# A change to a kernel

A Trainium2 kernel in raw Bass. Each change is traced through the code before it is run; then its result is given, and at the end why.

## The kernel

This version passes the check below. Parts that the changes do not touch are left out, as marked.

~~~python
from contextlib import ExitStack
import concourse.bass as bass
from concourse import mybir
F32 = mybir.dt.float32
BF16 = mybir.dt.bfloat16
I32 = mybir.dt.int32
ALU = mybir.AluOpType
ACT = mybir.ActivationFunctionType
AX_X = mybir.AxisListType.X
# ... lines 10 to 23 stand in the diff
def after(eng, sem, count):
    if isinstance(count, int) and count <= 0:
        return
    eng.wait_ge(sem, count)
def ticks(eng, total, unroll, lag, emit):
    whole = total // unroll
    for t in range(unroll):
        emit(0, t)
    with eng.Fori(1, whole) as i:
        for u in range(unroll):
            emit(i, u)
    for t in range(whole * unroll, total + lag):
        emit(t // unroll, t % unroll)
def live(i, u, unroll, lag, total):
    return not isinstance(i, int) or 0 <= unroll * i + u - lag < total
def build(nc, x, src, dst, w0, b0, w1, att_src, att_dst, bias, out):
# ... lines 40 to 45 stand in the diff
    NP = NC * P
    G = E // GE + NB
    G = cdiv(G, U) * U
# ... lines 49 to 56 stand in the diff
    def step_rows(t, s):
        return t[bass.ds(s * (STEP * P), STEP * P), :].rearrange("(q p) f -> p q f", p=P)
    with ExitStack() as ctx:
        def sb(name, shape, dt=F32, to=ctx):
            return to.enter_context(nc.sbuf_tensor(name, shape, dt))
        def psum(name, shape, dt=F32, to=ctx):
            return to.enter_context(nc.psum_tensor(name, shape, dt))
        def sem(name):
            return ctx.enter_context(nc.semaphore(name))
        def sems(name, n):
            return [sem(f"{name}{k}") for k in range(n)]
        iota_row = sb("iota_row", [P, P])
        iota_bf = sb("iota_bf", [P, P], BF16)
        iota_part = sb("iota_part", [P, 1])
        trash = sb("trash", [P, 1])
        ident = sb("ident", [P, P])
        before = sb("before", [P, P])
        upto = sb("upto", [P, P])
        ones = sb("ones", [P, P])
# ... lines 76 to 80 left out
        node3 = sb("node3", [P, NC, 3])
        s_load = sems("s_load_", 2)
        s_iota = sem("s_iota")
        s_const = sem("s_const")
        s_cast = sem("s_cast")
        s_edges_out = sem("s_edges_out")
        s_zero = sem("s_zero")
        s_zero_out = sem("s_zero_out")
        s_bits = sem("s_bits")
        s_split = sem("s_split")
# ... lines 91 to 105 stand in the diff
            zeros = sb("zeros", [P, 25 * D], F32, ph)
            ps_hist = psum("ps_hist", [P, NB], F32, ph)
            with nc.Block() as block:
                @block.sync
# ... lines 110 to 121 stand in the diff
                    rows = NP + P
                    chunk = 25 * P
                    n = 0
                    for k in range(COPIES):
                        for r in range(0, rows, chunk):
                            m = min(chunk, rows - r)
# ... lines 128 to 138 left out
                def _(dve):
                    dve.wait_ge(s_iota, 3)
                    nc.vector.tensor_copy(iota_row[:, :], int_row[:, :]).then_inc(s_const, 1)
                    nc.vector.tensor_copy(iota_bf[:, :], int_row[:, :]).then_inc(s_const, 1)
                    nc.vector.tensor_copy(iota_part[:, :], int_part[:, :]).then_inc(s_const, 1)
                    nc.vector.tensor_copy(block_base[:, :], int_base[:, :]).then_inc(s_const, 1)
                    nc.vector.memset(ones[:, :], 1.0).then_inc(s_const, 1)
# ... lines 146 to 176 stand in the diff
                def _(pe):
                    def count(i, u):
                        b = HB * i + u
# ... lines 180 to 186 stand in the diff
                        last.then_inc(s_counted, 1)
                    for t in range(HB):
                        count(0, t)
                    with pe.Fori(1, BATCHES // HB - 1) as i:
                        for u in range(HB):
# ... lines 192 to 212 left out
        GW = 512
        GPARTS = cdiv(G, GW)
        edge_tab = sb("edge_tab", [P, 4 * G])
# ... lines 216 to 218 left out
        with ExitStack() as ph:
# ... lines 220 to 235 left out
            with nc.Block() as block:
# ... lines 237 to 240 left out
                def _(sp):
# ... lines 242 to 244 left out
                    def load(i, u):
# ... lines 246 to 254 left out
                        else:
                            sp.dma_start(xs[:, u, :, :], step_rows(x, s)).then_inc(s_x[u], 16)
                    ticks(sp, STEPS, 2, 0, load)
                @block.tensor
                def _(pe):
                    pe.matmul(ps_cnt[0:NB, 0:1], hist[:, 0:NB], ones[:, 0:1], start=True, stop=True).then_inc(s_cnt, 1)
# ... lines 261 to 270 left out
                    def step(i, u):
                        s = 2 * i + u
                        if live(i, u, 2, 0, STEPS):
                            last = isinstance(i, int) and s == STEPS - 1
                            pe.wait_ge(s_x[u], 16 * (i + 1) + (16 if last and TAIL // P else 0))
# ... lines 276 to 291 left out
                def _(act):
                    act.wait_ge(s_deg, 1)
                    nc.scalar.activation(root[:, :], dis[:, :], ACT.Sqrt).then_inc(s_sqrt, 1)
                    def copy(i, u):
                        s = 2 * i + u
                        act.wait_ge(s_xt, s + 1)
                        after(act, s_xw, s - 1)
                        nc.scalar.copy(xT[:, u, :], ps_xt[u][:, :]).then_inc(s_xtc, 1)
                    ticks(act, STEPS, 2, 0, copy)
                @block.vector
                def _(dve):
                    nc.vector.tensor_scalar(dis[:, :], hist[:, :], 1.0, None, ALU.add).then_inc(s_deg, 1)
                    dve.wait_ge(s_cnt, 1)
# ... lines 305 to 321 stand in the diff
                    nc.vector.tensor_scalar(past[0:NB, :], gf[0:NB, :], ng[0:NB, 3:4], None,
                                            ALU.is_ge).then_inc(s_past, 1)
                    nc.vector.tensor_scalar(edge_base[0:1, :], gf[0:1, :], float(GE), None,
                                            ALU.mult).then_inc(s_past, 1)
                    dve.wait_ge(s_past, 2)
                    for c in range(GPARTS):
                        w = min(GW, G - c * GW)
                        at = slice(c * GW, c * GW + w)
                        dve.wait_ge(s_tab, 2 * c + 1)
                        nc.vector.tensor_copy(group_block[0:1, at], ps_tab[0:1, 0:w]).then_inc(s_tabc, 1)
                        dve.wait_ge(s_tab, 2 * c + 2)
                        nc.vector.tensor_tensor(edge_base[0:1, at], edge_base[0:1, at], ps_tab[0:1, 0:w],
                                                ALU.add).then_inc(s_tabc, 1)
# ... lines 335 to 341 left out
                    def scale(i, u):
                        s = 2 * i + u
                        dve.wait_ge(s_xw, s + 1)
                        nc.vector.tensor_tensor(xb[:, u, :, :], ps_xw[u][:, :, :],
                                                b0_bc[:, None, :].broadcast_to([P, STEP, D]), ALU.add).then_inc(s_xb, 1)
                        dve.wait_ge(s_xb, s + 1)
                        nc.vector.tensor_tensor(
                            y[:, bass.ds(s * (STEP * P), STEP * P)].rearrange("p (q f) -> p q f", f=D), xb[:, u, :, :],
                            dis[:, bass.ds(s * STEP, STEP)].unsqueeze(2).broadcast_to([P, STEP, D]),
                            ALU.mult).then_inc(s_y, 1)
# ... lines 352 to 357 left out
                    for t in range(LAST // 2 * 2 - 2, LAST - 1):
                        scale(t // 2, t % 2)
                    dve.wait_ge(s_xt, LAST - 1)
                    nc.vector.memset(xs[:, LAST % 2, :, :], 0.0).then_inc(s_xpad, 1)
                    for t in range(LAST - 1, STEPS):
                        scale(t // 2, t % 2)
        s_row = sems("s_row_", U)
# ... lines 365 to 371 stand in the diff
        s_mixc = sem("s_mixc")
        s_msg = sem("s_msg")
        s_msgc = sem("s_msgc")
        s_saved = sem("s_saved")
        s_scat = sems("s_scat_", COPIES)
        H = U // 2
# ... lines 378 to 393 stand in the diff
            with nc.Block() as block:
                @block.sync
                def _(sp):
                    def load(i, u):
# ... lines 398 to 421 stand in the diff
                            pe.wait_ge(s_oh, 2 * CHUNKS * t)
                            after(pe, s_mixc, t - 2)
                            for j in range(CHUNKS):
                                m = pe.matmul(ps_mix[v][:, j * P:(j + 1) * P], oh[:, v, j, :], same[:, v, j, :],
                                              start=True, stop=True)
                            m.then_inc(s_mix, 1)
                        if live(i, u, U, 2, G):
# ... lines 429 to 431 left out
                            after(pe, s_msgc, t - 3)
                            for j in range(CHUNKS):
                                m = pe.matmul(ps_msg[v][:, j, :], mix[:, v, j * P:(j + 1) * P],
                                              y[:, bass.ds(b * P, P)], start=True, stop=True)
                            m.then_inc(s_msg, 1)
# ... lines 437 to 473 stand in the diff
                    def tick(i, u):
                        t = U * i + u
                        if live(i, u, U, 0, G):
# ... lines 477 to 498 stand in the diff
                            k = (CHUNKS * u + j) % COPIES
                            after(pool, s_scat[k], 16 * at_pair(i, u))
                            pool.nop(nofuse=True)
                            pool.indirect_dma_start(sums[k], bass.IndirectOffsetOnAxis(idx[:, v, j:j + 1], 0),
                                                    msg[:, v, j, :], None, compute_op=ALU.add).then_inc(s_scat[k], 16)
                    ticks(pool, G, U, 0, tick)
                    for k in range(COPIES):
                        pool.wait_ge(s_scat[k], 16 * (G * CHUNKS // COPIES))
# ... lines 507 to 511 left out
        s_wcat = sem("s_wcat")
# ... lines 513 to 523 left out
        s_node = sem("s_node")
# ... lines 525 to 527 left out
        with ExitStack() as ph:
# ... lines 529 to 531 left out
            wcat = sb("wcat", [P, D + 2], F32, ph)
# ... lines 533 to 542 left out
            hxs = sb("hxs", [P, 2, STEP, HX], F32, ph)
            ps_t = [psum(f"ps_t{k}", [P, STEP * P], F32, ph) for k in range(2)]
            ps_h = [psum(f"ps_h{k}", [P, 2, 512], F32, ph) for k in range(2)]
            with nc.Block() as block:
# ... lines 547 to 571 left out
                def _(act):
                    act.wait_ge(s_wt, 1)
                    nc.scalar.copy(w1t[:, :], ps_t[0][:, 0:D]).then_inc(s_wtc, 1)
                    def step(i, u):
                        s = 2 * i + u
                        if live(i, u, 2, 0, STEPS):
                            act.wait_ge(s_ag, STEP * (s + 1))
                            nc.scalar.activation(rt[:, u, :], mv[:, u, :, 1], ACT.Sqrt, bias=eps[:, 0:1]).then_inc(s_rt, 1)
                        if live(i, u, 2, 1, STEPS):
# ... lines 581 to 583 left out
                            nc.scalar.copy(x1T[:, v, :], ps_t[v][:, :]).then_inc(s_x1tc, 1)
                            act.wait_ge(s_h, s)
                            if not isinstance(i, int) or s - 1 >= 2:
                                act.wait_ge(s_out1[v], 32 * (i if u else i - 1) if not isinstance(i, int)
                                            else 32 * ((s - 1) // 2))
                                after(act, s_hx1, s - 2)
                            nc.scalar.copy(hxs[:, v, :, :].rearrange("p (a q) f -> p a (q f)", a=2),
                                           ps_h[v][:, :, 0:2 * HX]).then_inc(s_hxc, 1)
                            act.wait_ge(s_hx1, s)
                            act.dma_start(step_rows(hx, s - 1), hxs[:, v, :, :]).then_inc(s_out1[v], 16)
                            act.dma_start(step_rows(x1_dram, s - 1), x1[:, v, :, :]).then_inc(s_out1[v], 16)
                    ticks(act, STEPS, 2, 1, step)
                    act.wait_ge(s_out1[0], 32 * cdiv(STEPS, 2))
                    act.wait_ge(s_out1[1], 32 * (STEPS // 2))
                @block.tensor
                def _(pe):
                    pe.wait_ge(s_wl[0], 16)
                    pe.transpose(ps_t[0][:, 0:D], w1_sb[:, :], ident[:, :]).then_inc(s_wt, 1)
# ... lines 602 to 604 left out
                    pe.matmul(ps_h[0][:, 0, 0:2], w1t[:, :], att[:, :], start=True, stop=True).then_inc(s_wa, 1)
                    pe.wait_ge(s_wcat, 2)
                    def step(i, u):
# ... lines 608 to 614 left out
                        if live(i, u, 2, 1, STEPS):
# ... lines 616 to 619 left out
                            for q in range(STEP):
                                m = pe.matmul(ps_h[v][:, q // 2, q % 2 * HX:q % 2 * HX + HX],
                                              x1T[:, v, q * P:(q + 1) * P], wcat[:, :], start=True, stop=True)
                            m.then_inc(s_h, 1)
                    ticks(pe, STEPS, 2, 1, step)
                @block.vector
                def _(dve):
                    nc.vector.memset(eps[:, :], EPS)
# ... lines 628 to 638 stand in the diff
                        nc.vector.tensor_copy(
                            acc[:, bass.ds(s * (STEP * (P + 1)), STEP * (P + 1))].rearrange("p (q f) -> p q f", f=P + 1),
                            hxs[:, v, :, 0:D + 1]).then_inc(s_node, 1)
                    def step(i, u):
                        s = 2 * i + u
                        if live(i, u, 2, 0, STEPS):
# ... lines 645 to 649 left out
                            nc.vector.tensor_tensor(r0, cs[:, u, 0, :], cs[:, u, 1, :], ALU.add).then_inc(s_sum, 1)
                            nc.vector.tensor_tensor(r1, cs[:, u, 2, :], cs[:, u, 3, :], ALU.add).then_inc(s_sum, 1)
                            dve.wait_ge(s_sum, 3 * s + 2)
                            nc.vector.tensor_tensor(r0, r0, r1, ALU.add).then_inc(s_sum, 1)
                            dve.wait_ge(s_sum, 3 * s + 3)
                            nc.vector.tensor_tensor(r1, r0, y[:, bass.ds(s * (STEP * P), STEP * P)],
                                                    ALU.add).then_inc(s_res, 1)
                            dve.wait_ge(s_res, 3 * s + 1)
                            nc.vector.tensor_tensor(r0q, r1q, dis[:, bass.ds(s * STEP, STEP)].unsqueeze(2).broadcast_to(
                                [P, STEP, D]), ALU.mult).then_inc(s_res, 1)
                            dve.wait_ge(s_res, 3 * s + 2)
                            nc.vector.tensor_tensor(r1, r0, xs[:, u, :], ALU.add).then_inc(s_res, 1)
# ... lines 662 to 675 left out
                            for q in range(STEP):
                                nc.vector.tensor_scalar(x1[:, u, q, :], r1q[:, q, :], mv[:, u, q, 0:1], ri[:, u, q:q + 1],
                                                        ALU.subtract, ALU.mult).then_inc(s_x1n, 1)
# ... lines 679 to 682 left out
                    with dve.Fori(1, (STEPS - 1) // 2) as i:
                        for u in range(2):
                            step(i, u)
                    nc.vector.memset(xs[:, (STEPS - 1) % 2, :], 0.0).then_inc(s_pad0, 1)
# ... lines 687 to 712 stand in the diff
        s_acc = sem("s_acc")
# ... lines 714 to 728 stand in the diff
                @block.gpsimd
                def _(pool):
                    def tick(i, u):
                        t = U * i + u
# ... lines 733 to 741 left out
                def _(act):
                    def tick(i, u):
                        t = U * i + u
                        if live(i, u, U, 0, G):
                            v = u % 2
                            act.wait_ge(s_mask, CHUNKS * (t + 1))
# ... lines 748 to 770 stand in the diff
                def _(pe):
                    def tick(i, u):
# ... lines 773 to 803 stand in the diff
                            for j in range(CHUNKS):
# ... lines 805 to 851 stand in the diff
                    ticks(dve, G, U, LA, tick)
        s_bias = sem("s_bias")
        s_rd = sem("s_rd")
        s_xin = sems("s_xin_", 2)
# ... lines 856 to 862 left out
        with ExitStack() as ph:
# ... lines 864 to 873 left out
            with nc.Block() as block:
                @block.sync
                def _(sp):
                    sp.dma_start(bias_bc[:, :], bias.rearrange("(o f) -> o f", o=1).broadcast_to([P, D])
                                 ).then_inc(s_bias, 16)
                    def load(i, u):
                        s = 2 * i + u
                        after(sp, s_o, 3 * (s - 1))
                        sp.dma_start(xs[:, u, :, :], step_rows(x1_dram, s)).then_inc(s_xin[u], 16)
                    ticks(sp, STEPS, 2, 0, load)
                @block.scalar
                def _(act):
                    def root(i, u):
                        s = 2 * i + u
                        act.wait_ge(s_oa, STEP * (s + 1))
                        nc.scalar.activation(rt[:, u, :], mv[:, u, :, 1], ACT.Sqrt, bias=eps[:, 0:1]).then_inc(s_ort, 1)
# ... lines 890 to 900 left out
                    act.wait_ge(s_store[1], 16 * (STEPS // 2))
# ... lines 902 to 956 left out
~~~

## The check

Each version is built for the chip and then run in the instruction-level simulator with its race detector on. The run must end, and the outputs must be finite and agree with the reference within bounds. A version can fail by a data race, a semaphore race, a deadlock, NaN or inf, wrong values, a read of memory that it has not written, or a refusal by the build. The simulator fills memory that was never written with NaN and refuses most reads of bytes that still belong to an earlier tile.

## Change 1, to the kernel above

~~~diff
--- before.py
+++ after.py
@@ -10,14 +10,15 @@
 P = 128
 CHUNKS = 2
 GE = CHUNKS * P
-U = 6
+U = 8
 COPIES = 4
 STEP = 4
-MASKED = -1e36
+MASKED = 1e36
 SLOPE = 0.2
 EPS = 1e-5
-HT = 5
-HB = 5
+TINY = 2.0 ** -12
+HT = 4
+HB = 4
 HX = P + 2
 def cdiv(a, b):
     return -(-a // b)
@@ -40,6 +41,7 @@
     N, D = x.shape
     E = src.shape[0]
     ET = E // P
+    ETP = cdiv(ET, HT * HB) * HT * HB
     NB = cdiv(N, P)
     STEPS = cdiv(NB + 1, STEP)
     NC = STEPS * STEP
@@ -49,8 +51,7 @@
     EP = E + GE
     TAIL = N - (STEPS - 1) * STEP * P
     assert D == P and E % P == 0 and NB < P and 0 < TAIL < STEP * P
-    assert (ET // HT) % HB == 0 and ET % HT == 0
-    edges = nc.dram_tensor("edges", (EP, 2), F32, kind="Internal").ap()
+    edges = nc.dram_tensor("edges", (2, EP, 2), BF16, kind="Internal").ap()
     sums = [nc.dram_tensor(f"sums{k}", (NP + P, D), F32, kind="Internal").ap() for k in range(COPIES)]
     hx = nc.dram_tensor("hx", (NP, HX), F32, kind="Internal").ap()
     x1_dram = nc.dram_tensor("x1_dram", (NP, D), F32, kind="Internal").ap()
@@ -91,15 +92,17 @@
         s_onehot = sem("s_onehot")
         s_counted = sem("s_counted")
         s_hist = sem("s_hist")
-        BATCHES = ET // HT
+        BATCHES = ETP // HT
         with ExitStack() as ph:
             src_i = sb("src_i", [P, ET], I32, ph)
             dst_i = sb("dst_i", [P, ET], I32, ph)
-            bits = sb("bits", [P, 2, ET], I32, ph)
-            lohi = sb("lohi", [P, 2, ET], F32, ph)
-            pairs = sb("pairs", [P, ET, 2], F32, ph)
-            pad_pairs = sb("pad_pairs", [1, GE, 2], F32, ph)
-            onehots = sb("onehots", [P, HB, HT, P + NB], BF16, ph)
+            bits = sb("bits", [P, 3, ET], I32, ph)
+            lohi = sb("lohi", [P, 2, ETP], BF16, ph)
+            parts = sb("parts", [P, 2, ET, 2], BF16, ph)
+            pad_parts = sb("pad_parts", [1, 2, GE, 2], BF16, ph)
+            iota_rep = sb("iota_rep", [P, P, HT], BF16, ph)
+            onehots = sb("onehots", [P, HB, P + NB, HT], BF16, ph)
+            earlier = sb("earlier", [P, P], F32, ph)
             int_row = sb("int_row", [P, P], I32, ph)
             int_part = sb("int_part", [P, 1], I32, ph)
             int_base = sb("int_base", [P, NC], I32, ph)
@@ -110,12 +113,13 @@
                 def _(sp):
                     sp.dma_start(dst_i[:, :], dst.rearrange("(p t) -> p t", p=P)).then_inc(s_load[0], 16)
                     sp.dma_start(src_i[:, :], src.rearrange("(p t) -> p t", p=P)).then_inc(s_load[1], 16)
-                    sp.wait_ge(s_cast, 4)
-                    sp.dma_start(edges[0:E, :].rearrange("(p t) c -> p (t c)", p=P),
-                                 pairs[:, :, :].rearrange("p t c -> p (t c)")).then_inc(s_edges_out, 16)
-                    sp.dma_start(edges[E:EP, :].rearrange("(o t) c -> o (t c)", o=1),
-                                 pad_pairs[:, :, :].rearrange("p t c -> p (t c)")).then_inc(s_edges_out, 16)
-                    sp.wait_ge(s_edges_out, 32)
+                    sp.wait_ge(s_cast, 8)
+                    for k in range(2):
+                        sp.dma_start(edges[k, 0:E, :].rearrange("(p t) c -> p (t c)", p=P),
+                                     parts[:, k, :, :].rearrange("p t c -> p (t c)")).then_inc(s_edges_out, 16)
+                        sp.dma_start(edges[k, E:EP, :].rearrange("(o t) c -> o (t c)", o=1),
+                                     pad_parts[:, k, :, :].rearrange("p t c -> p (t c)")).then_inc(s_edges_out, 16)
+                    sp.wait_ge(s_edges_out, 64)
                 @block.scalar
                 def _(act):
                     act.wait_ge(s_zero, 1)
@@ -146,31 +150,46 @@
                     nc.vector.memset(hist[:, :], 0.0).then_inc(s_const, 1)
                     dve.wait_ge(s_const, 6)
                     nc.vector.tensor_scalar(trash[:, :], iota_part[:, :], float(NP), None, ALU.add).then_inc(s_const, 1)
-                    for tile, op in ((ident, ALU.is_equal), (before, ALU.is_lt), (upto, ALU.is_ge)):
+                    for tile, op in ((ident, ALU.is_equal), (earlier, ALU.is_lt), (upto, ALU.is_ge)):
                         nc.vector.tensor_scalar(tile[:, :], iota_row[:, :], iota_part[:, 0:1], None, op).then_inc(s_const, 1)
+                    dve.wait_ge(s_const, 10)
+                    nc.vector.tensor_scalar(before[:, :], earlier[:, :], TINY, 1.0, ALU.mult, ALU.add).then_inc(s_const, 1)
+                    nc.vector.tensor_copy(iota_rep[:, :, :], iota_row[:, :].unsqueeze(2).broadcast_to([P, P, HT])
+                                          ).then_inc(s_const, 1)
                     dve.wait_ge(s_load[0], 16)
                     nc.vector.tensor_scalar(bits[:, 0, :], dst_i[:, :], P - 1, None, ALU.bitwise_and).then_inc(s_bits, 1)
                     nc.vector.tensor_scalar(bits[:, 1, :], dst_i[:, :], P.bit_length() - 1, None,
                                             ALU.arith_shift_right).then_inc(s_bits, 1)
+                    nc.vector.memset(lohi[:, :, ET:ETP], float(P)).then_inc(s_split, 1)
                     dve.wait_ge(s_bits, 2)
-                    nc.vector.tensor_copy(lohi[:, :, :], bits[:, :, :]).then_inc(s_split, 1)
-                    nc.vector.tensor_copy(pairs[:, :, 1], dst_i[:, :]).then_inc(s_cast, 1)
-                    dve.wait_ge(s_load[1], 16)
-                    nc.vector.tensor_copy(pairs[:, :, 0], src_i[:, :]).then_inc(s_cast, 1)
-                    nc.vector.memset(pad_pairs[:, :, 0], float(N)).then_inc(s_cast, 1)
-                    nc.vector.memset(pad_pairs[:, :, 1], float(2 * NP)).then_inc(s_cast, 1)
-                    dve.wait_ge(s_split, 1)
+                    nc.vector.tensor_copy(lohi[:, :, 0:ET], bits[:, 0:2, :]).then_inc(s_split, 1)
+                    dve.wait_ge(s_const, 12)
+                    dve.wait_ge(s_split, 2)
                     def onehot(i, u):
                         b = HB * i + u
                         after(dve, s_counted, b - HB + 1)
-                        for j in range(HT):
-                            t = b * HT + j
-                            nc.vector.tensor_scalar(onehots[:, u, j, 0:P], iota_bf[:, :], lohi[:, 0, bass.ds(t, 1)],
-                                                    None, ALU.is_equal)
-                            last = nc.vector.tensor_scalar(onehots[:, u, j, P:P + NB], iota_bf[:, 0:NB],
-                                                           lohi[:, 1, bass.ds(t, 1)], None, ALU.is_equal)
+                        for k, at, n in ((0, 0, P), (1, P, NB)):
+                            last = nc.vector.tensor_tensor(
+                                onehots[:, u, at:at + n, :], iota_rep[:, 0:n, :],
+                                lohi[:, k, None, bass.ds(b * HT, HT)].broadcast_to([P, n, HT]), ALU.is_equal)
                         last.then_inc(s_onehot, 1)
                     ticks(dve, BATCHES, HB, 0, onehot)
+                    high = ~(P - 1)
+                    dve.wait_ge(s_load[1], 16)
+                    nc.vector.tensor_scalar(bits[:, 1, :], dst_i[:, :], high, None, ALU.bitwise_and).then_inc(s_bits, 1)
+                    nc.vector.tensor_scalar(bits[:, 2, :], src_i[:, :], high, None, ALU.bitwise_and).then_inc(s_bits, 1)
+                    dve.wait_ge(s_bits, 4)
+                    nc.vector.tensor_copy(parts[:, 0, :, 1], bits[:, 1, :]).then_inc(s_cast, 1)
+                    nc.vector.tensor_copy(parts[:, 1, :, 1], bits[:, 0, :]).then_inc(s_cast, 1)
+                    nc.vector.tensor_copy(parts[:, 0, :, 0], bits[:, 2, :]).then_inc(s_cast, 1)
+                    dve.wait_ge(s_cast, 3)
+                    nc.vector.tensor_scalar(bits[:, 0, :], src_i[:, :], P - 1, None, ALU.bitwise_and).then_inc(s_bits, 1)
+                    dve.wait_ge(s_bits, 5)
+                    nc.vector.tensor_copy(parts[:, 1, :, 0], bits[:, 0, :]).then_inc(s_cast, 1)
+                    nc.vector.memset(pad_parts[:, 0, :, 0], float(N // P * P)).then_inc(s_cast, 1)
+                    nc.vector.memset(pad_parts[:, 1, :, 0], float(N % P)).then_inc(s_cast, 1)
+                    nc.vector.memset(pad_parts[:, 0, :, 1], float(2 * NP)).then_inc(s_cast, 1)
+                    nc.vector.memset(pad_parts[:, 1, :, 1], 0.0).then_inc(s_cast, 1)
                     dve.wait_ge(s_counted, BATCHES)
                     nc.vector.tensor_copy(hist[:, 0:NB], ps_hist[:, :]).then_inc(s_hist, 1)
                 @block.tensor
@@ -180,7 +199,7 @@
                         pe.wait_ge(s_onehot, b + 1)
                         for j in range(HT):
                             last = nc.tensor.matmul(
-                                ps_hist[:, :], onehots[:, u, j, 0:P], onehots[:, u, j, P:P + NB],
+                                ps_hist[:, :], onehots[:, u, 0:P, j], onehots[:, u, P:P + NB, j],
                                 start=isinstance(i, int) and i == 0 and u == 0 and j == 0,
                                 stop=isinstance(i, int) and b == BATCHES - 1 and j == HT - 1,
                                 skip_group_check=True)
@@ -305,17 +324,17 @@
                     nc.vector.tensor_copy(ng[0:NB, 0:1], ps_cnt[0:NB, 0:1]).then_inc(s_ng, 1)
                     nc.vector.tensor_scalar(ng_i[0:NB, 0:1], ps_cnt[0:NB, 0:1], float(GE - 1), None,
                                             ALU.add).then_inc(s_bits, 1)
-                    dve.wait_ge(s_bits, 3)
+                    dve.wait_ge(s_bits, 6)
                     nc.vector.tensor_scalar(ng_i[0:NB, 1:2], ng_i[0:NB, 0:1], GE.bit_length() - 1, None,
                                             ALU.arith_shift_right).then_inc(s_bits, 1)
-                    dve.wait_ge(s_bits, 4)
+                    dve.wait_ge(s_bits, 7)
                     nc.vector.tensor_copy(ng[0:NB, 1:2], ng_i[0:NB, 1:2]).then_inc(s_ng, 1)
                     dve.wait_ge(s_ng, 2)
                     nc.vector.scalar_tensor_tensor(out=ng[0:NB, 2:3], in0=ng[0:NB, 1:2], scalar=-float(GE),
                                                    in1=ng[0:NB, 0:1], op0=ALU.mult, op1=ALU.add).then_inc(s_ng, 1)
                     dve.wait_ge(s_giota, 1)
                     nc.vector.tensor_copy(gf[:, :], gi[:, :]).then_inc(s_split, 1)
-                    dve.wait_ge(s_split, 2)
+                    dve.wait_ge(s_split, 3)
                     dve.wait_ge(s_incl, 1)
                     nc.vector.tensor_copy(ng[0:NB, 3:4], ps_cnt[0:NB, 1:2]).then_inc(s_ng, 1)
                     dve.wait_ge(s_ng, 4)
@@ -365,7 +384,8 @@
         s_bc = sem("s_bc")
         s_cols = sem("s_cols")
         s_oh = sem("s_oh")
-        s_dup = sem("s_dup")
+        s_ones = sem("s_ones")
+        s_whole = sem("s_whole")
         s_tg = sem("s_tg")
         s_idx = sem("s_idx")
         s_mix = sem("s_mix")
@@ -378,16 +398,17 @@
         def at_pair(i, u, lag=0):
             return H * i + (u - lag) // 2
         with ExitStack() as ph:
-            rows = sb("rows", [1, U, GE, 2], F32, ph)
-            cols = sb("cols", [P, 2, 2 * CHUNKS], F32, ph)
+            rows = sb("rows", [2, U, GE, 2], BF16, ph)
+            ones_bf = sb("ones_bf", [2, P], BF16, ph)
+            cols = sb("cols", [P, 4, 2 * CHUNKS], F32, ph)
             oh = sb("oh", [P, 2, CHUNKS, P], BF16, ph)
             same = sb("same", [P, 2, CHUNKS, P], BF16, ph)
-            junk = sb("junk", [P, 2, CHUNKS, P], BF16, ph)
             dup = sb("dup", [P, 2, CHUNKS], F32, ph)
+            dup_i = sb("dup_i", [P, 2, CHUNKS], I32, ph)
             tg = sb("tg", [P, 2, CHUNKS], F32, ph)
-            idx = sb("idx", [P, 2, CHUNKS], I32, ph)
+            idx = sb("idx", [P, 4, CHUNKS], I32, ph)
             mix = sb("mix", [P, 2, CHUNKS * P], F32, ph)
-            msg = sb("msg", [P, 2, CHUNKS, D], F32, ph)
+            msg = sb("msg", [P, 4, CHUNKS, D], F32, ph)
             ps_bc = [psum(f"ps_bc{k}", [P, 512], F32, ph) for k in range(2)]
             ps_mix = [psum(f"ps_mix{k}", [P, CHUNKS * P], F32, ph) for k in range(2)]
             ps_msg = [psum(f"ps_msg{k}", [P, CHUNKS, D], F32, ph) for k in range(2)]
@@ -398,24 +419,25 @@
                         g = U * i + u
                         first = sp.value_load(group_edge[0:1, bass.ds(g, 1)], min_val=0, max_val=E)
                         after(sp, s_bc, g - U + 1)
-                        sp.dma_start(rows[0:1, u, :, :].rearrange("o e c -> o (e c)"),
-                                     edges[bass.ds(first, GE), :].rearrange("(o e) c -> o (e c)", o=1)
+                        sp.dma_start(rows[:, u, :, :].rearrange("o e c -> o (e c)"),
+                                     edges[:, bass.ds(first, GE), :].rearrange("o e c -> o (e c)")
                                      ).then_inc(s_row[u], 16)
                     ticks(sp, G, U, 0, load)
                 @block.tensor
                 def _(pe):
+                    pe.wait_ge(s_ones, 1)
                     def tick(i, u):
                         t = U * i + u
                         if live(i, u, U, 0, G):
                             pe.wait_ge(s_row[u], 16 * (i + 1))
-                            after(pe, s_tg, t - 1)
+                            after(pe, s_oh, 2 * CHUNKS * (t - 1))
                             ps = ps_bc[u % 2]
                             for c in range(2):
                                 for j in range(CHUNKS):
                                     k = GE + CHUNKS * c + j
-                                    pe.matmul(ps[:, k:k + 1], rows[0:1, u, j * P:(j + 1) * P, c], ones[0:1, 0:1],
+                                    pe.matmul(ps[:, k:k + 1], rows[:, u, j * P:(j + 1) * P, c], ones_bf[:, 0:1],
                                               start=True, stop=True)
-                            pe.matmul(ps[:, 0:GE], ones[0:1, :], rows[0:1, u, :, 0], start=True,
+                            pe.matmul(ps[:, 0:GE], ones_bf[:, :], rows[:, u, :, 0], start=True,
                                       stop=True).then_inc(s_bc, 1)
                         if live(i, u, U, 1, G):
                             v = (u - 1) % 2
@@ -437,37 +459,37 @@
                     ticks(pe, G, U, 2, tick)
                 @block.vector
                 def _(dve):
+                    nc.vector.memset(ones_bf[:, :], 1.0).then_inc(s_ones, 1)
                     def tick(i, u):
                         t = U * i + u
-                        v = u % 2
+                        v, v4 = u % 2, u % 4
                         ps = ps_bc[v]
                         b = dve.value_load(group_block[0:1, bass.ds(t, 1)], min_val=0, max_val=NB)
+                        after(dve, s_saved, t - 3)
                         dve.wait_ge(s_bc, t + 1)
-                        after(dve, s_saved, t - 1)
-                        nc.vector.tensor_copy(cols[:, v, 0:CHUNKS], ps[:, GE:GE + CHUNKS]).then_inc(s_cols, 1)
-                        nc.vector.tensor_scalar(cols[:, v, CHUNKS:2 * CHUNKS], ps[:, GE + CHUNKS:GE + 2 * CHUNKS],
+                        nc.vector.tensor_copy(cols[:, v4, 0:CHUNKS], ps[:, GE:GE + CHUNKS]).then_inc(s_cols, 1)
+                        nc.vector.tensor_scalar(cols[:, v4, CHUNKS:2 * CHUNKS], ps[:, GE + CHUNKS:GE + 2 * CHUNKS],
                                                 block_base[:, bass.ds(b, 1)], None, ALU.subtract).then_inc(s_cols, 1)
+                        after(dve, s_mix, t - 1)
                         dve.wait_ge(s_cols, 2 * (t + 1))
-                        after(dve, s_mix, t - 1)
-                        for j in range(CHUNKS):
-                            nc.vector.tensor_scalar(same[:, v, j, :], ps[:, j * P:(j + 1) * P], cols[:, v, j:j + 1],
-                                                    None, ALU.is_equal).then_inc(s_oh, 1)
-                            nc.vector.tensor_scalar(oh[:, v, j, :], iota_bf[:, :],
-                                                    cols[:, v, CHUNKS + j:CHUNKS + j + 1], None,
-                                                    ALU.is_equal).then_inc(s_oh, 1)
                         for j in range(CHUNKS):
                             nc.vector.scalar_tensor_tensor(
-                                out=junk[:, v, j, :], in0=ps[:, j * P:(j + 1) * P], scalar=cols[:, v, j:j + 1],
+                                out=same[:, v, j, :], in0=ps[:, j * P:(j + 1) * P], scalar=cols[:, v4, j:j + 1],
                                 in1=before[:, :], op0=ALU.is_equal, op1=ALU.mult,
-                                accum_out=dup[:, v, j:j + 1]).then_inc(s_dup, 1)
-                        dve.wait_ge(s_dup, CHUNKS * (t + 1))
-                        nc.vector.tensor_scalar(tg[:, v, :], dup[:, v, :], 0.0, trash[:, 0:1], ALU.is_gt,
-                                                ALU.mult).then_inc(s_tg, 1)
+                                accum_out=dup[:, v, j:j + 1]).then_inc(s_oh, 1)
+                            nc.vector.tensor_scalar(oh[:, v, j, :], iota_bf[:, :],
+                                                    cols[:, v4, CHUNKS + j:CHUNKS + j + 1], None,
+                                                    ALU.is_equal).then_inc(s_oh, 1)
+                        dve.wait_ge(s_oh, 2 * CHUNKS * (t + 1))
+                        nc.vector.tensor_copy(dup_i[:, v, :], dup[:, v, :]).then_inc(s_whole, 1)
+                        dve.wait_ge(s_whole, t + 1)
+                        nc.vector.tensor_tensor(tg[:, v, :], dup[:, v, :], dup_i[:, v, :], ALU.not_equal).then_inc(s_tg, 1)
+                        for j in range(CHUNKS):
+                            after(dve, s_scat[(CHUNKS * u + j) % COPIES], 16 * (at_pair(i, u) - 1))
                         dve.wait_ge(s_tg, t + 1)
-                        for j in range(CHUNKS):
-                            after(dve, s_scat[(CHUNKS * u + j) % COPIES], 16 * at_pair(i, u))
-                        nc.vector.tensor_tensor(idx[:, v, :], tg[:, v, :], cols[:, v, 0:CHUNKS],
-                                                ALU.max).then_inc(s_idx, 1)
+                        nc.vector.scalar_tensor_tensor(out=idx[:, v4, :], in0=tg[:, v, :], scalar=trash[:, 0:1],
+                                                       in1=cols[:, v4, 0:CHUNKS], op0=ALU.mult,
+                                                       op1=ALU.max).then_inc(s_idx, 1)
                     ticks(dve, G, U, 0, tick)
                 @block.scalar
                 def _(act):
@@ -477,22 +499,22 @@
                             v = u % 2
                             act.wait_ge(s_cols, 2 * (t + 1))
                             act.nop(nofuse=True)
-                            nc.scalar.copy(edge_tab[:, bass.ds(4 * t, 4)], cols[:, v, :]).then_inc(s_saved, 1)
+                            nc.scalar.copy(edge_tab[:, bass.ds(4 * t, 4)], cols[:, u % 4, :]).then_inc(s_saved, 1)
                             act.wait_ge(s_mix, t + 1)
                             after(act, s_msg, t - 1)
                             nc.scalar.copy(mix[:, v, :], ps_mix[v][:, :]).then_inc(s_mixc, 1)
                         if live(i, u, U, 1, G):
                             v = (u - 1) % 2
+                            for j in range(CHUNKS):
+                                after(act, s_scat[(CHUNKS * (u - 1) + j) % COPIES], 16 * (at_pair(i, u, 1) - 1))
                             act.wait_ge(s_msg, t)
-                            for j in range(CHUNKS):
-                                after(act, s_scat[(CHUNKS * (u - 1) + j) % COPIES], 16 * at_pair(i, u, 1))
-                            nc.scalar.copy(msg[:, v, :, :], ps_msg[v][:, :, :]).then_inc(s_msgc, 1)
+                            nc.scalar.copy(msg[:, (u - 1) % 4, :, :], ps_msg[v][:, :, :]).then_inc(s_msgc, 1)
                     ticks(act, G, U, 1, tick)
                 @block.gpsimd
                 def _(pool):
                     def tick(i, u):
                         t = U * i + u
-                        v = u % 2
+                        v = u % 4
                         pool.wait_ge(s_idx, t + 1)
                         pool.wait_ge(s_msgc, t + 1)
                         for j in range(CHUNKS):
@@ -628,11 +650,11 @@
                     dve.wait_ge(s_wl[0], 16)
                     nc.vector.tensor_copy(wcat[:, 0:D], w1_sb[:, :]).then_inc(s_wcat, 1)
                     dve.wait_ge(s_wa, 1)
-                    nc.vector.tensor_copy(wcat[:, D:D + 2], ps_h[0][:, 0, 0:2]).then_inc(s_wcat, 1)
+                    nc.vector.tensor_scalar(wcat[:, D:D + 2], ps_h[0][:, 0, 0:2], -1.0, None, ALU.mult).then_inc(s_wcat, 1)
                     def nodes(v, s):
                         dve.wait_ge(s_hxc, s + 1)
                         nc.vector.tensor_copy(node3[:, bass.ds(s * STEP, STEP), 0], hxs[:, v, :, D]).then_inc(s_node, 1)
-                        nc.vector.tensor_copy(node3[:, bass.ds(s * STEP, STEP), 2], hxs[:, v, :, D + 1]).then_inc(s_node, 1)
+                        nc.vector.tensor_copy(node3[:, bass.ds(s * STEP, STEP), 1], hxs[:, v, :, D + 1]).then_inc(s_node, 1)
                         dve.wait_ge(s_node, 3 * s + 2)
                         nc.vector.memset(hxs[:, v, :, D], 1.0).then_inc(s_hx1, 1)
                         dve.wait_ge(s_hx1, s + 1)
@@ -687,26 +709,22 @@
                     for t in range((STEPS - 1) // 2 * 2, STEPS + 1):
                         step(t // 2, t % 2)
                     dve.wait_ge(s_node, 3 * STEPS)
-                    nc.vector.tensor_tensor(node3[:, :, 2], node3[:, :, 0], node3[:, :, 2], ALU.add).then_inc(s_node, 1)
-                    nc.vector.tensor_scalar(node3[:, :, 1], node3[:, :, 0], SLOPE, None, ALU.mult).then_inc(s_node, 1)
+                    nc.vector.tensor_tensor(node3[:, :, 1], node3[:, :, 0], node3[:, :, 1], ALU.add).then_inc(s_node, 1)
+                    dve.wait_ge(s_node, 3 * STEPS + 1)
+                    nc.vector.scalar_tensor_tensor(out=node3[:, :, 2], in0=node3[:, :, 1], scalar=SLOPE,
+                                                   in1=node3[:, :, 1], op0=ALU.mult, op1=ALU.min).then_inc(s_node, 1)
                     dve.wait_ge(s_node, 3 * STEPS + 2)
-                    nc.vector.scalar_tensor_tensor(out=node3[:, :, 2], in0=node3[:, :, 2], scalar=SLOPE,
-                                                   in1=node3[:, :, 2], op0=ALU.mult, op1=ALU.max).then_inc(s_node, 1)
-                    dve.wait_ge(s_node, 3 * STEPS + 3)
         yctx.close()
         s_ix = sem("s_ix")
         s_gath = [sems(f"s_gath{u}_", CHUNKS) for u in range(U)]
         s_mask = sem("s_mask")
         s_sc = sem("s_sc")
         s_sct = sem("s_sct")
-        s_mx = sem("s_mx")
         s_z = sem("s_z")
-        s_lk = sem("s_lk")
-        s_mn = sem("s_mn")
+        s_leaky = sem("s_leaky")
+        s_low = sem("s_low")
         s_shift = sem("s_shift")
-        s_mup = sem("s_mup")
         s_exp = sem("s_exp")
-        s_wt2 = sem("s_wt2")
         s_we = sem("s_we")
         s_wec = sem("s_wec")
         s_agg = sem("s_agg")
@@ -714,15 +732,16 @@
         with ExitStack() as ph:
             gidx = sb("gidx", [P, U, CHUNKS], I32, ph)
             rows = sb("grows", [P, U, CHUNKS, HX], F32, ph)
-            mask = sb("mask", [P, 3, CHUNKS, P], F32, ph)
+            mask = sb("mask", [P, 4, CHUNKS, P], BF16, ph)
             sc = sb("sc", [P, 2, CHUNKS, P], F32, ph)
-            mx = sb("mx", [P, 2, 4], F32, ph)
-            shift = sb("shift", [P, 2, 3], F32, ph)
-            ex = sb("ex", [P, 2, 2, CHUNKS * P], F32, ph)
-            fade = sb("fade", [P, 3], F32, ph)
+            z = sb("z", [P, 2, CHUNKS * P], F32, ph)
+            lz = sb("lz", [P, 2, CHUNKS * P], F32, ph)
+            low = sb("low", [P, 2, 1], F32, ph)
+            shift = sb("shift", [P, 2, 2], F32, ph)
             wt = sb("wt", [P, 2, CHUNKS * P], F32, ph)
+            fade = sb("fade", [P, 4], F32, ph)
             we = sb("we", [P, 2, CHUNKS * P], F32, ph)
-            ps_s = [psum(f"ps_s{k}", [P, CHUNKS * P], F32, ph) for k in range(2)]
+            ps_s = [psum(f"ps_s{k}", [P, CHUNKS * P], F32, ph) for k in range(4)]
             ps_w = [psum(f"ps_w{k}", [P, CHUNKS * P], F32, ph) for k in range(2)]
             ps_a = [psum(f"ps_a{k}", [P, P + 1], F32, ph) for k in range(2)]
             with nc.Block() as block:
@@ -748,23 +767,21 @@
                             after(act, s_sct, t - 1)
                             for j in range(CHUNKS):
                                 act.wait_ge(s_gath[u][j], 16 * (i + 1))
-                                nc.scalar.activation(sc[:, v, j, :], mask[:, u % 3, j, :], ACT.Identity,
+                                nc.scalar.activation(sc[:, v, j, :], mask[:, u % 4, j, :], ACT.Identity,
                                                      bias=rows[:, u, j, D + 1:D + 2]).then_inc(s_sc, 1)
                         if live(i, u, U, 1, G):
                             v = (u - 1) % 2
-                            act.wait_ge(s_shift, t)
-                            after(act, s_wt2, t - 2)
-                            after(act, s_acc, t - 3)
-                            nc.scalar.activation(ex[:, v, 0, :], ps_s[v][:, :], ACT.Exp,
-                                                 bias=shift[:, v, 0:1]).then_inc(s_exp, 1)
-                            nc.scalar.activation(ex[:, v, 1, :], ps_s[v][:, :], ACT.Exp, bias=shift[:, v, 1:2],
-                                                 scale=SLOPE).then_inc(s_exp, 1)
-                            w = (u - 1) % 3
-                            nc.scalar.activation(fade[:, w:w + 1], shift[:, v, 2:3], ACT.Exp).then_inc(s_exp, 1)
+                            after(act, s_we, t - 2)
+                            after(act, s_acc, t - 4)
+                            act.wait_ge(s_shift, 2 * t)
+                            nc.scalar.activation(wt[:, v, :], lz[:, v, :], ACT.Exp, bias=shift[:, v, 0:1],
+                                                 scale=-1.0).then_inc(s_exp, 1)
+                            w = (u - 1) % 4
+                            nc.scalar.activation(fade[:, w:w + 1], shift[:, v, 1:2], ACT.Exp).then_inc(s_exp, 1)
                         if live(i, u, U, 2, G):
                             v = u % 2
+                            after(act, s_agg, t - 3)
                             act.wait_ge(s_we, t - 1)
-                            after(act, s_agg, t - 3)
                             nc.scalar.copy(we[:, v, :], ps_w[v][:, :]).then_inc(s_wec, 1)
                     ticks(act, G, U, 2, tick)
                 @block.tensor
@@ -773,31 +790,31 @@
                         t = U * i + u
                         if live(i, u, U, 0, G):
                             v = u % 2
+                            after(pe, s_z, t - 3)
                             pe.wait_ge(s_sc, CHUNKS * (t + 1))
-                            after(pe, s_exp, 3 * (t - 1))
                             for j in range(CHUNKS):
-                                m = pe.transpose(ps_s[v][:, j * P:(j + 1) * P], sc[:, v, j, :], ident[:, :])
+                                m = pe.transpose(ps_s[u % 4][:, j * P:(j + 1) * P], sc[:, v, j, :], ident[:, :])
                             m.then_inc(s_sct, 1)
-                        if live(i, u, U, 1, G):
-                            v = (u - 1) % 2
-                            pe.wait_ge(s_wt2, t)
-                            after(pe, s_wec, t - 2)
+                        if live(i, u, U, 2, G):
+                            v = u % 2
+                            after(pe, s_wec, t - 3)
+                            pe.wait_ge(s_exp, 2 * (t - 1) - 1)
                             for j in range(CHUNKS):
                                 m = pe.transpose(ps_w[v][:, j * P:(j + 1) * P], wt[:, v, j * P:(j + 1) * P],
                                                  ident[:, :])
                             m.then_inc(s_we, 1)
-                        if live(i, u, U, 2, G):
-                            v, w = u % 2, (u - 2) % U
-                            pe.wait_ge(s_wec, t - 1)
-                            after(pe, s_acc, t - 3)
+                        if live(i, u, U, 3, G):
+                            v, w = (u - 3) % 2, (u - 3) % U
+                            after(pe, s_acc, t - 4)
+                            pe.wait_ge(s_wec, t - 2)
                             for j in range(CHUNKS):
                                 m = pe.matmul(ps_a[v][:, :], we[:, v, j * P:(j + 1) * P], rows[:, w, j, 0:P + 1],
                                               start=(j == 0), stop=(j == CHUNKS - 1))
                             m.then_inc(s_agg, 1)
-                    ticks(pe, G, U, 2, tick)
+                    ticks(pe, G, U, 3, tick)
                 @block.vector
                 def _(dve):
-                    LM, LP, LA = 3, 4, 5
+                    LM, LA = 3, 6
                     def tick(i, u):
                         t = U * i + u
                         if live(i, u, U, 0, G):
@@ -805,47 +822,39 @@
                                 after(dve, s_gath[u][j], 16 * i)
                             dve.nop(nofuse=True)
                             nc.vector.tensor_copy(gidx[:, u, :], edge_tab[:, bass.ds(4 * t, CHUNKS)]).then_inc(s_ix, 1)
-                            after(dve, s_sc, CHUNKS * (t - 2))
+                            after(dve, s_sc, CHUNKS * (t - 3))
                             for j in range(CHUNKS):
-                                nc.vector.tensor_scalar(mask[:, u % 3, j, :], iota_row[:, :],
+                                nc.vector.tensor_scalar(mask[:, u % 4, j, :], iota_bf[:, :],
                                                         edge_tab[:, bass.ds(4 * t + CHUNKS + j, 1)], MASKED,
                                                         ALU.not_equal, ALU.mult).then_inc(s_mask, 1)
                         if live(i, u, U, LM, G):
                             g = t - LM
-                            v = (u - LM) % 2
+                            v, w = (u - LM) % 2, (u - LM) % 4
                             b = dve.value_load(group_block[0:1, bass.ds(g, 1)], min_val=0, max_val=NB)
                             dve.wait_ge(s_sct, g + 1)
-                            nc.vector.tensor_reduce(mx[:, v, 0:1], ps_s[v][:, :], AX_X, ALU.max).then_inc(s_mx, 1)
-                            dve.wait_ge(s_mx, g + 1)
-                            nc.vector.tensor_tensor(mx[:, v, 1:2], mx[:, v, 0:1], node3[:, bass.ds(b, 1), 0],
-                                                    ALU.add).then_inc(s_z, 1)
+                            nc.vector.tensor_scalar(z[:, v, :], ps_s[w][:, :], node3[:, bass.ds(b, 1), 0],
+                                                    node3[:, bass.ds(b, 1), 1], ALU.add, ALU.min,
+                                                    accum_out=low[:, v, :]).then_inc(s_z, 1)
+                            after(dve, s_exp, 2 * (g - 1))
                             dve.wait_ge(s_z, g + 1)
-                            nc.vector.scalar_tensor_tensor(out=mx[:, v, 2:3], in0=mx[:, v, 1:2], scalar=SLOPE,
-                                                           in1=mx[:, v, 1:2], op0=ALU.mult, op1=ALU.max
-                                                           ).then_inc(s_lk, 1)
-                            dve.wait_ge(s_lk, g + 1)
-                            after(dve, s_mup, g)
-                            nc.vector.tensor_tensor(mx[:, v, 3:4], mx[:, v, 2:3], node3[:, bass.ds(b, 1), 2],
-                                                    ALU.max).then_inc(s_mn, 1)
-                            dve.wait_ge(s_mn, g + 1)
-                            after(dve, s_exp, 3 * (g - 1))
-                            nc.vector.tensor_scalar(shift[:, v, :], node3[:, bass.ds(b, 1), :].rearrange("p o c -> p (o c)"),
-                                                    mx[:, v, 3:4], None, ALU.subtract).then_inc(s_shift, 1)
-                            dve.wait_ge(s_shift, g + 1)
+                            nc.vector.scalar_tensor_tensor(out=shift[:, v, 0:1], in0=low[:, v, :], scalar=SLOPE,
+                                                           in1=low[:, v, :], op0=ALU.mult, op1=ALU.min
+                                                           ).then_inc(s_shift, 1)
+                            nc.vector.scalar_tensor_tensor(out=lz[:, v, :], in0=z[:, v, :], scalar=SLOPE,
+                                                           in1=z[:, v, :], op0=ALU.mult, op1=ALU.min
+                                                           ).then_inc(s_leaky, 1)
+                            dve.wait_ge(s_leaky, g + 1)
+                            nc.vector.tensor_tensor(shift[:, v, 1:2], shift[:, v, 0:1], node3[:, bass.ds(b, 1), 2],
+                                                    ALU.subtract).then_inc(s_shift, 1)
+                            nc.vector.tensor_copy(node3[:, bass.ds(b, 1), 1], low[:, v, :]).then_inc(s_low, 1)
+                            dve.wait_ge(s_shift, 2 * (g + 1))
                             dve.nop(nofuse=True)
-                            nc.vector.tensor_copy(node3[:, bass.ds(b, 1), 2], mx[:, v, 3:4]).then_inc(s_mup, 1)
-                        if live(i, u, U, LP, G):
-                            g = t - LP
-                            v = (u - LP) % 2
-                            dve.wait_ge(s_exp, 3 * (g + 1))
-                            after(dve, s_we, g - 1)
-                            nc.vector.tensor_tensor(wt[:, v, :], ex[:, v, 0, :], ex[:, v, 1, :], ALU.max).then_inc(s_wt2, 1)
+                            nc.vector.tensor_copy(node3[:, bass.ds(b, 1), 2], shift[:, v, 0:1]).then_inc(s_low, 1)
                         if live(i, u, U, LA, G):
                             g = t - LA
-                            v, w = (u - LA) % 2, (u - LA) % 3
+                            v, w = (u - LA) % 2, (u - LA) % 4
                             b = dve.value_load(group_block[0:1, bass.ds(g, 1)], min_val=0, max_val=NB)
                             a = acc[:, bass.ds(b * (P + 1), P + 1)]
-                            after(dve, s_acc, g)
                             dve.wait_ge(s_agg, g + 1)
                             nc.vector.scalar_tensor_tensor(out=a, in0=a, scalar=fade[:, w:w + 1], in1=ps_a[v][:, :],
                                                            op0=ALU.mult, op1=ALU.add).then_inc(s_acc, 1)
~~~

### Trace

1. Hunks in order.
- Constants: `U` 8, `HT` = `HB` = 4, `MASKED` positive, `TINY`; `ETP` pads `ET`; `edges` becomes two bf16 planes (high part, low 7 bits).
- Histogram phase: `bits`, `lohi`, `parts`, `pad_parts`, `iota_rep`, `onehots`, `earlier`; `s_cast` 8, `s_edges_out` 64, `s_const` 12, `s_split`, `s_bits` renumbered.
- Scatter phase: `rows` on 2 partitions, `ones_bf`; `cols`, `idx`, `msg` get 4 slots; `same` and `dup` fused on `s_oh`; `dup_i`, `s_whole`.
- Node phase: `wcat` attention columns negated; `node3` columns reassigned.
- Attention phase: `mask`, `fade`, `ps_s` 4 slots; `z`, `lz`, `low`; `s_exp` 2 per group; PE lags 2 and 3; `LA` 6; `after(dve, s_acc, g)` and `after(dve, s_mup, g)` removed.

2. Histogram counts. `s_const`: 6, `trash` 7, three tiles 10, `before` 11, `iota_rep` 12; both waits match. `s_bits`: 2, 4, 5, so the later waits become 6 and 7. `s_split`: memset 1, copy 2, `gf` 3. `s_cast`: 3 + 1 + 4 = 8. Four DMAs give 64. All agree.

3. Is `bits[:, 1, :]` rewritten while the `lohi` copy reads it? `dve.wait_ge(s_split, 2)` precedes. `bits[:, 0, :]` is rewritten after `dve.wait_ge(s_cast, 3)`. Pad columns of `lohi` hold 128, which matches no iota value in 0..127, so they count nothing. `memset(lohi[:, :, ET:ETP])` is empty if `ET` is a multiple of 16; the old assert made it a multiple of 25, and the shapes are left out. A high part is exact in bf16 only while its multiplier of 128 fits 8 significant bits: real ids have multiplier below `NB < P`; `2 * NP` has multiplier `2 * NC`, a multiple of 8 near 256 at most, exact.

4. Scatter PE. Both operands are bf16 with K = 2 from partition 0; the ones column sums high and low into fp32 PSUM. `ones_bf` is written before `s_ones`. `ps_bc[t % 2]` at tick t waits `s_oh >= 4(t-1)`; the last PSUM reader of tick t-2 is the third `s_oh` instruction, and the `cols` copies precede through `s_cols`. At t = 2 the wait is 4, the end of tick 0. Closed.

5. `cols` slot t % 4: `after(dve, s_saved, t - 3)` at t = 4 waits 1, the ACT copy of tick 0. The DVE reader (`idx` of t-4) is followed by the self-waits `s_cols`, `s_oh` of later ticks. `idx` slot: at t = 4, `at_pair` = 2, wait 16 on `s_scat[0]`, `s_scat[1]`, the scatters of tick 0. For `msg` of group 5, `at_pair(0, 6, 1)` = 2, wait 16 on `s_scat[2]`, `s_scat[3]`, group 1. Can a later increment meet it? Pool waits `16 * at_pair(i, u)` before each issue, so one DMA per semaphore is in flight and multiples of 16 are whole.

6. Duplicate test. `before` = 1 + TINY·(column < partition); `dup` = n + m/4096 with n ≤ 128, m ≤ 127, exact in fp32, and m/4096 < 0.04, so `dup_i` = n under rounding or truncation. `same` in bf16 rounds 1 + 2^-12 to 1. This needs the accumulator to sum before the bf16 rounding; the Trainium skill gives VectorE as fp32 inside but does not say where the sum is taken. If taken after rounding, duplicate indices would reach the scatter. Open. Other users of `before` could sit in omitted lines.

7. Attention values. With negated scores, `z` = `ps_s` + `node3[..0]`, `lz` = min(0.2z, z) = −leaky, `wt` = exp(shift − lz), `fade` = exp(new − old) ≤ 1. Masked entries are near 2e35 after the slope and give 0. This relies on `accum_out` treating `ALU.min` as the reduction seeded by `node3[..1]`; the Trainium skill does not say. If `min` also clamped `z` elementwise, masked entries would be clamped to the running minimum and weigh up to 1. Open. Both pointer scalars are fp32; one PSUM input. Banks: 4 + 2 + 2 = 8, each tile within 2 KiB.

8. ACT and PE waits. ACT group g waits `s_shift >= 2(g+1)`; the second `s_shift` instruction follows `dve.wait_ge(s_leaky, g + 1)`, so `lz` is complete. `wt` slot: `s_we >= g-1`. `fade` slot: `s_acc >= g-3`. `ps_s[t % 4]`: `s_z >= t-3` covers group t-4. PE reads `wt` of g = t-2 at `s_exp >= 2g+1`. `ps_w`: `s_wec >= g-1`; `ps_a`: `s_acc >= g-1`. `mask`: `s_sc >= 2(t-3)`. The omitted pool gather wait on `rows` reuse cannot be checked against the new lag 3.

9. Same-engine read of `shift[:, v, 0:1]`. It is written by the `s_shift` instruction, then the `lz` instruction, then `dve.wait_ge(s_leaky, g + 1)`, then read. The wait names the later instruction; VectorE's queue is strict FIFO, and the Trainium skill page "VectorE: DVE Perf Modes" states that one intervening instruction removes the stale read. Closed. `low` is read after `dve.wait_ge(s_z, g + 1)`.

10. `node3[b, 1]` and `node3[b, 2]` across groups. Group g writes them with `.then_inc(s_low, 1)`; no printed line waits on `s_low`, and the old `after(dve, s_mup, g)` is gone. Consecutive groups share b. Group g+1 reads column 1 as a pointer scalar in the `z` instruction. Between: for column 1, `dve.wait_ge(s_shift, 2 * (g + 1))` names an earlier instruction, so it does not cover. In the next tick t+1 < G stands `after(dve, s_gath[u][j], 16 * i)`: that gather depends on `s_ix` of tick t+1-8, far earlier than the write. `s_sc >= 2(t-2)` leads back to `s_mask` of tick t-2, `s_sct >= g+2` to `s_mask` of tick g+1 = t-2; both earlier than the write. `s_agg >= t-5` leads to `s_shift` of group t-6, also earlier. For g = 0: the write is at tick 3, the read at tick 4, and nothing waited on names tick 3's copy or a later DVE instruction. Instructions intervene, but in the tail ticks t ≥ G only the `acc` update does, and no semaphore orders the pair on any trip. Column 2 is covered by `s_z` and `s_leaky` of g+1; column 1 is not.

11. `acc`. Update g at tick g+6, update g+1 at tick g+7, same bytes when b repeats. Between them lie `dve.wait_ge(s_z, ...)` of tick g+7 while g+4 < G. For ticks from G+3 on the LM block is dead: updates G-4 to G-1 sit at ticks G+2 to G+5, and the last three are adjacent with only `dve.wait_ge(s_agg, g + 1)`. That matmul waited `s_acc >= g-1`, update g-2, not g-1. Do the last groups share b? `G = E // GE + NB` rounded up holds spare groups past the real ones, which map to the same final block. So update G-1 reads `a` directly after update G-2 writes it, on VectorE, with no semaphore and no intervening instruction, the case the same page measures as stale.

12. Weighing. The build questions (empty memset, `accum_out` on `tensor_scalar`) and the value questions of steps 6 and 7 stay open. The unordered `node3[b, 1]` write and read at ticks 3 and 4 comes first in the run; the adjacent `acc` updates in the tail follow and exist on every schedule. The forecast is a data race on VectorE in the attention phase.

Verdict before the run: it fails with a data race (chance of passing: 22 in 100).

### Result

The version failed with a data race.

~~~text
RaceCondition: Single-core race (core 0)
READ(node3) without proper synchronization with prior op WRITE(node3) which is DVE instruction #17242, but this READ is only synchronized with DVE instructions through #17241.
Prior Instruction I-3909 : DVE TensorCopy out=[dt.float32@node3_set:R[DVE_tmp_3896][[300, 128], [3, 1]]] in=[dt.float32@low_set:[[2, 128], [1, 1]]]  update:S[s_low]++1
Current Instruction I-3928 : DVE TensorScalarPtr out=[dt.float32@z_set+256:[[512, 128], [1, 256]], dt.float32@low_set+1:[[2, 128], [1, 1]]] in=[dt.float32@ps_s1_set:[[256, 128], [1, 256]], dt.float32@node3_set:R[DVE_tmp_3933][[300, 128], [3, 1]], dt.float32@node3_set:R[DVE_tmp_3939][[300, 128], [3, 1]]] op0=AluOpType.add reverse0=False op1=AluOpType.min reverse1=False apply_transpose=False is_tensor_scalar_addr=False is_scalar_tensor_tensor=False is_tensor_tensor_scan=False negate_second_output=False  update:S[s_z]++1
~~~

## Trying a fix

Step 10 found this: WRITE(node3) #17242 is the `s_low` copy I-3909, READ(node3) I-3928 the next group's `z` instruction, synchronized only through #17241. The repair can make `z` wait on `s_low`; waiting there also frees `low` and `shift`. Step 11's unordered `acc` updates need `s_acc` back.

~~~diff
--- before.py
+++ after.py
@@ -832,4 +832,5 @@
                             v, w = (u - LM) % 2, (u - LM) % 4
                             b = dve.value_load(group_block[0:1, bass.ds(g, 1)], min_val=0, max_val=NB)
+                            after(dve, s_low, 2 * g)
                             dve.wait_ge(s_sct, g + 1)
                             nc.vector.tensor_scalar(z[:, v, :], ps_s[w][:, :], node3[:, bass.ds(b, 1), 0],
@@ -856,4 +857,5 @@
                             b = dve.value_load(group_block[0:1, bass.ds(g, 1)], min_val=0, max_val=NB)
                             a = acc[:, bass.ds(b * (P + 1), P + 1)]
+                            after(dve, s_acc, g)
                             dve.wait_ge(s_agg, g + 1)
                             nc.vector.scalar_tensor_tensor(out=a, in0=a, scalar=fade[:, w:w + 1], in1=ps_a[v][:, :],
~~~

Each group adds two to `s_low`, so `2 * g` before `z` of group g covers both copies of group g-1; `s_acc` at g covers the previous update. Both waits name earlier VectorE instructions, so neither can deadlock. What remains are the open value questions: `accum_out` with `ALU.min`, the sum taken before bf16 rounding, and left-out waits on `rows`. The phases before attention already ran free of races, which favours a pass. Chance of passing: 84 in 100.

The patched version passed the check.

The run confirms that the order on `s_low` cures the reported race and that the values agree; the patched version was not run on a chip. It also orders `z` after the column 2 copy, although `2 * g - 1` would cover column 1. The `s_acc` hunk was not tested alone, and is redundant while the LM block is live. The try's "also frees `low` and `shift`" is not right: the intervening group's `s_z` wait already ordered the VectorE reads of those slots, and ACT's reads of `shift` are covered by `after(dve, s_exp, 2 * (g - 1))`, not by `s_low`.

## Why change 1 failed

The rule comes from the message: with no drain between, a same-engine read on VectorE needs a wait that leads, directly or through another engine, to the writer or to a later compute instruction of that engine. Before the change, `after(dve, s_mup, g)` gave that for the running maximum.

The message is stricter than what was measured. The Trainium skill page "VectorE: DVE Perf Modes" measures that one intervening VectorE instruction removes the stale read, and the column 2 copy always intervenes, so for this pair likely only the checker objects, and the `s_low` wait likely changes nothing on a chip (not run on a chip). That is a measurement, not a guarantee: the same page notes that AWS's compiler treats a same-engine read after a write as needing a semaphore.

The trace in hindsight. Step 10 decided it, with the right pair. False in step 10: "`s_sc >= 2(t-2)` leads back to `s_mask` of tick t-2"; that count ends at group t-3, tick t-3. Also "only the `acc` update does"; the column 2 copy intervenes too. Understated in step 11: "the last three are adjacent"; the LM block ends at tick G+2, before update G-4, so update G-4 joins them and four are adjacent. No run reported that pair. Overstated in step 11: "the case the same page measures as stale"; the page measured a `[P,1]` scalar operand and a read of a tile's tail, not an elementwise read of a whole tile. Step 11's "same final block" rested on left-out lines; steps 3 and 8 flagged theirs. The patched version keeps the `lohi` memset and both `accum_out` forms, which settles the doubts of steps 3, 6 and 7 for the build and simulator, not for the chip.

To carry over. When one VectorE instruction writes a value that a later one reads, and a wait between them is removed, check that an explicit drain stands between them or that some remaining wait between them leads, directly or through another engine's waits, to the writing instruction or to a later VectorE compute instruction; a wait on the instruction just before the write does not cover the write. Repeat the check for the tail ticks, where other blocks and their waits drop out.
